# A change to a kernel

A Trainium2 kernel in raw Bass. Each change is traced through the code before it is run; then its result is given, and at the end why.

## The inputs

From the reference program:

~~~python
kernel_name = 'mk_xattn_ffn_d1_seqx_r2_272f84'
~~~

The reference program's inputs, by name, type and shape:

~~~text
x: float32 [2, 1024, 2048]
ctx_4096: float32 [2, 2048, 2048]
L0_xattn_x1_scale: float32 [1]
L0_xattn_x1_zp: float32 [1]
L0_xattn_x2_scale: float32 [1]
L0_xattn_x2_zp: float32 [1]
L0_ffn_W_base: float32 [2048, 2048]
L0_ffn_b_base: float32 [2048]
L0_ffn_W_router: float32 [8, 2048]
L0_ffn_lora_A: float32 [8, 16, 2048]
L0_ffn_lora_B: float32 [8, 2048, 16]
~~~

## The kernel

This version passes the check below. Parts that the changes do not touch are left out, as marked.

~~~python
# ... lines 1 to 6 stand in the diff
    F16 = mybir.dt.float16
    BF16 = mybir.dt.bfloat16
    U8 = mybir.dt.uint8
    U16 = mybir.dt.uint16
    I32 = mybir.dt.int32
# ... lines 12 to 18 stand in the diff
    HF = 1024
    CH = 512
    NPAIR = 8
    NI = 2 * NPAIR
# ... lines 23 to 25 left out
    KB = 1024
    ctx = ExitStack()
    with ctx:
        sem = lambda n: ctx.enter_context(nc.semaphore(n))
# ... lines 30 to 35 stand in the diff
        CS = [at(f"CS{i}", [128, HF], F32, R1 + i * 4 * KB) for i in range(4)]
        XU = [at(f"XU{i}", [128, D], U8, R1 + (16 + 2 * i) * KB) for i in range(2)]
        XV = [at(f"XV{i}", [128, KT // 2, 128, 2], U8, R1 + (20 + 2 * i) * KB) for i in range(2)]
        XR = at("XR", [128, 2, 10, HF], F32, R1 + 24 * KB)
        CU = [at(f"CU{i}", [128, HF], U8, R5 + 8 * KB + i * KB) for i in range(4)]
# ... lines 41 to 46 stand in the diff
        S0R, S1R, R2A, R2B, S4R = R0, R0 + 16 * KB, R2, R2 + 16 * KB, R4
        RB = [R1 + i * 16 * KB for i in range(4)]
        FB = {B11: fb("FB11", S0R), "B12": fb("FB12", RB[0]), B21: fb("FB21", RB[1]), B22: fb("FB22", S1R),
              T3: fb("FT3", RB[0]), T2: fb("FT2", RB[2]), T1: fb("FT1", S4R), T4: fb("FT4", RB[1])}
        WJ = at("WJ", [128, 8, 4, 128], F16, RB[3])
        HOME = {B11: RB[3], B21: S0R, T2: R2B, T1: RB[2], B22: S4R, T3: S1R, T4: RB[0]}
        HOME1 = {B11: R2B, T3: S1R, T2: RB[2], B21: S4R, B22: RB[0], T1: S0R, T4: RB[3]}
        WS = [[at(f"WS{h}{k}", [128, 8, 4, 2, 2, 64], F16, home[k]) for k in range(7)] for h, home in enumerate((HOME, HOME1))]
        FX1 = {B11: fb("FX11", R2A), B22: fb("FX22", RB[3]), B21: fb("FX21", S0R)}
        FY1 = [at(f"FY{p}", [128, 4, 4, 128], F32, (R4 + 24 * KB, R5)[p]) for p in range(2)]
        ARW = at("ARW", [128, 48, 136], F16, R2A)
# ... lines 58 to 68 stand in the diff
            n = mybir.dt.size(dt)
            for v in shape[1:]:
# ... lines 71 to 79 left out
        LN_AT = top[0]
        LN = small("LN", [128, NT, 8], F32)
        ON = small("ON", [128, 128], BF16)
        CT = small("CT", [128, 8, 2], F32)
        ST1 = small("ST1", [128, 2, 4, 6], F32)
        MV = small("MV", [128, NT, 2], F32)
        L2 = small("L2", [128, 4, NT], F32)
        JK = small("JK", [128, 1], F32)
        IO = small("IO", [128, 8], F32)
        IOI = small("IOI", [128, 8], I32)
        FS = small("FS", [128, 20], F32)
        FM = small("FM", [128, 20], F32)
        FX = small("FX", [128, 1], F32)
        FR = small("FR", [128, 32], F32)
# ... lines 94 to 98 left out
        RT = small("RT", [128, 2, 64], F32)
        HW = small("HW", [128, 2, 2, 128], F16)
# ... lines 101 to 106 stand in the diff
        z1, z2, s1, s2 = S4[:, 1:2], S4[:, 3:4], S4[:, 0:1], S4[:, 2:3]
        s_cst = sem("s_cst")
        s_k = sem("s_k")
        s_pk = sem("s_pk")
        s_dv = sem("s_dv")
# ... lines 112 to 120 left out
        s_u8 = sem("s_u8")
# ... lines 122 to 128 left out
        s_sp = [[sem(f"s_sp{h}_{t}") for t in range(NT)] for h in range(2)]
        s_br = sem("s_br")
        s_hd = sem("s_hd")
        s_bd = sem("s_bd")
# ... lines 133 to 138 stand in the diff
        s_al = sem("s_al")
        s_aw = sem("s_aw")
        s_ar = sem("s_ar")
        s_b2 = sem("s_b2")
# ... lines 143 to 148 stand in the diff
        s_wh = sem("s_wh")
        s_wl = sem("s_wl")
# ... lines 151 to 157 left out
        s_ss = sem("s_ss")
        s_hi = sem("s_hi")
        s_lo = sem("s_lo")
        s_xt = [sem(f"s_xt{i}") for i in range(7)]
        s_pe = sem("s_pe")
# ... lines 163 to 167 left out
        s_ex = sem("s_ex")
        s_mx = sem("s_mx")
# ... lines 170 to 176 stand in the diff
        x_slot = lambda t: SLOT_OF[t]
        again = lambda t: t >= 8 and SLOT_OF[t] < 8
# ... lines 179 to 181 left out
        def slots_free(eng, h, *slots):
            tiles = [max(t for t in range(NT) if SLOT_OF[t] == s) for s in slots]
            eng.wait_ge(s_b2, max(grp(t // 8, h, t % 8) for t in tiles) + 1)
            for t in tiles:
                eng.wait_ge(s_sp[h][t], 16)
        def plan(*lines):
            steps = []
            for word in " ".join(lines).split():
                kind = word.rstrip("0123456789-")
                a, _, z = word[len(kind):].partition("-")
                steps += [(kind, i) for i in range(int(a), int(z or a) + 1)]
# ... lines 193 to 207 stand in the diff
        def ctx_quantised(eng, u):
            eng.wait_ge(s_cp, C_P.index(u) + 1)
        def ctx_centred(eng, u):
            if u in K_V:
                eng.wait_ge(s_kv, K_V.index(u) + 1)
            else:
                eng.wait_ge(s_ks, K_S.index(u) + 1)
        def x_centred(eng, t, part=1):
            s, v = (s_vv, V_V) if t in V_V else (s_vs, V_S)
            eng.wait_ge(s, v.index(t) + 1 + (part if 0 in v else 0))
        def centre_x(eng, t, op, s):
            if t >= 8:
                eng.wait_ge(s_mm, grp(0, 1, t - 8) + 1)
# ... lines 221 to 236 left out
        A11, A12, A22, S1, S3, S2, S4C = range(7)
        PROD = [("P1", A11, B11, "X"), ("P2", A12, B21, "Z"), ("P6", S2, T2, "X"), ("P5", S1, T1, "X"),
# ... lines 239 to 245 left out
        PI = {q: n for n, q in enumerate(q for q in range(NI) if q != NPAIR)}
# ... lines 247 to 268 left out
        SLOT = {(0, j): j for j in range(7)}
        for i in range(1, NI):
            for j in range(7):
                SLOT[i, j] = SLOT[i - 1, j if i == NPAIR else freed(i - 1, j)[1]]
        XT_USE = {(i, j): sum(SLOT[q, m] == SLOT[i, j] for q in range(i) if q != NPAIR for m in range(7)) + 1
                  for i in range(NI) if i != NPAIR for j in range(7)}
        for j in range(7):
# ... lines 276 to 291 stand in the diff
        part_of = lambda h, blk, p, x: WS[h][blk][:, 4 * p:4 * p + 4, :, x, :, :].rearrange("p j k a b -> p (j k) (a b)")
        hi_of = lambda h, blk, p: part_of(h, blk, p, 0)
        lo_of = lambda h, blk, p: part_of(h, blk, p, 1)
        low1 = lambda blk, p: 14 + 2 * SPLIT1.index(blk) + p + 1
        sum1 = lambda blk: 4 + SUMS1.index(blk) + 1
        block = ctx.enter_context(nc.Block())
        @block.sync
        def _(sp):
            sp.dma_start(S4[:, :], sc.partition_broadcast(128)).then_inc(s_cst, 16)
            def xload(t):
                s = x_slot(t)
                if t == 0:
                    for h in range(2):
                        sp.dma_start(XR[:, h, 0, :], x[0, :, h * HF:(h + 1) * HF]).then_inc(s_x0[h], 16)
# ... lines 306 to 319 left out
            def spill_a(t):
                sp.wait_ge(s_rm, 1)
                sp.wait_ge(s_ev, grp(0, 0, t) + 1)
                sp.dma_start(x1d[t, :, 0:HF], XR[:, 0, x_slot(t), :]).then_inc(s_sp[0][t], 16)
            def spill_b(t):
                sp.wait_ge(s_ev, grp(0, 1, t) + 1)
                sp.dma_start(x1d[t, :, HF:D], XR[:, 1, x_slot(t), :]).then_inc(s_sp[1][t], 16)
# ... lines 327 to 329 left out
            def qtrans(t):
# ... lines 331 to 333 left out
                n = KT // 2 // parts
                for i in range(parts):
# ... lines 336 to 353 stand in the diff
            def oload(i, *quads):
                for e, o in quads:
# ... lines 356 to 364 left out
                    sp.dma_start(OQ[b][:, :], x1d[t, :, col:col + CH]).then_inc(s_ol[b], 16)
# ... lines 366 to 379 left out
            def rload1(q):
                blk = RAWS[q]
                ki, oj = {"B12": (0, 1), B11: (0, 0), B22: (1, 1), B21: (1, 0)}[blk]
                piece = lambda j, n: wt[16 + 8 * oj + j:16 + 8 * oj + j + n, :, 8 * ki:8 * ki + 8, :].rearrange("j p k n -> p j (k n)")
                if q == 0:
                    sp.wait_ge(s_lo, 7 * NPAIR)
                    for p in range(2):
                        sp.dma_start(FY1[p][:, :, :, :].rearrange("p j a n -> p j (a n)"), piece(4 * p, 4)).then_inc(s_wr[q], 16)
                    return
                sp.wait_ge(s_pe, PE_N[NPAIR - 1, {B11: "h", B22: "P1", B21: "P2"}[blk]])
                sp.dma_start(FX1[blk][:, :, :, :].rearrange("p j a n -> p j (a n)"), piece(0, 8)).then_inc(s_wr[q], 16)
            def ctrans(q, j):
                n = 7 * PI[q] + j
                if q == 0:
                    sp.wait_ge(s_mm, grp(1, 1, j + 1) + 1)
                else:
# ... lines 396 to 402 stand in the diff
                    sp.wait_ge(s_pe, PE_N[i - 2, "P4"])
                    sp.wait_ge(s_hs[i % 2], 16 * (i // 2))
                sp.dma_start_transpose(HT[i % 2][:, :, :, :].rearrange("p a b t -> p (a b) t"),
                                       HW[:, :, :, :].rearrange("p a b t -> p (a b t)")).then_inc(s_ht[i % 2], 16)
            def hload(i):
                sp.wait_ge(s_pe, PE_N[i - 2, "P4"])
                sp.wait_ge(s_hs[i % 2], 16 * (NPAIR // 2))
# ... lines 410 to 414 left out
                sp.dma_start(ARW[:, :, :], arwd).then_inc(s_ar, 16)
            def bload(h):
# ... lines 417 to 423 stand in the diff
            ctxr = ctxd.rearrange("b (k p e) n -> b k e p n", p=128, e=2)
            for kind, i in SYNC:
                {"X": xload, "A": lambda t: xhalf(t, 0), "B": lambda t: xhalf(t, 1), "C": cload, "T": qtrans, "F": fload, "P": spill_a, "R": spill_b, "Y": yload, "W": rload}[kind](i)
# ... lines 427 to 429 left out
            oload(0, (0, 0), (0, 1), (1, 0))
            ctrans(0, 3)
# ... lines 432 to 444 stand in the diff
                    rload1(3)
                    oload(NPAIR, (0, 0), (0, 1), (1, 0))
                    bload(1)
                    yload(NPAIR + 1)
                    oload(NPAIR, (1, 1))
                    hload(NPAIR)
                    continue
                if q is None:
# ... lines 453 to 461 stand in the diff
                        if i < NPAIR:
# ... lines 463 to 468 left out
            for b in range(7):
                sp.wait_ge(s_os[b], 16 * (NI if b == 3 else NI // 2))
        @block.gpsimd
        def _(pool):
            pool.memset(ON[:, :], 1.0)
            pool.iota(IOI[:, :], [[1, 8]], base=0, channel_multiplier=0).then_inc(s_pk, 1)
            def quantise_ctx(u):
# ... lines 476 to 479 left out
            def spill_a(t):
                pool.wait_ge(s_rm, 2)
                pool.wait_ge(s_ev, grp(1, 0, t - 8) + 1)
                pool.dma_start(x1d[t, :, 0:HF], XR[:, 0, x_slot(t), :]).then_inc(s_sp[0][t], 16)
# ... lines 484 to 494 stand in the diff
                pool.dma_start(arwd[:, 24:48, :], ALO[:, :, :]).then_inc(s_aw, 16)
            def store(i, *quads):
                for e, o in quads:
                    b = obuf(i, (e, o))
                    col = half(i) * HF + o * CH
                    pool.wait_ge(s_rd, RD_N[i, last(i, (e, o))])
                    pool.dma_start(out[2 * pair(i) + e, :, col:col + CH], OQ[b][:, :]).then_inc(s_os[b], 16)
            def hstore(i):
                pool.wait_ge(s_ht[i % 2], 16 * (i // 2 + 1))
                pool.dma_start(htd[i], HT[i % 2][:, :, :, :].rearrange("p a b t -> p (a b t)")).then_inc(s_hs[i % 2], 16)
# ... lines 505 to 529 stand in the diff
            act.wait_ge(s_pk, 1)
            act.activation(JK[:, :], ON[:, 0:1], ACT.Identity)
# ... lines 532 to 551 left out
            def cc(u):
# ... lines 553 to 559 left out
                act.activation(QC[h][:, kt, :], CU[u % 4][:, :], ACT.Identity, bias=k(C2N)).then_inc(s_ks, 1)
            def ahi(_):
                act.wait_ge(s_fs, 1)
                act.wait_ge(s_fa, 1)
                for lo, hi, c in ((0, 128, 0), (128, 136, 1)):
                    act.activation(AHI[:, 0:16, lo:hi], ARS[:, :, lo:hi], ACT.Copy, scale=SI[:, c:c + 1].bitcast(F32)).then_inc(s_ah, 1)
                act.wait_ge(s_al, 3)
                for lo, hi, c in ((0, 128, 0), (128, 136, 1)):
                    act.activation(AHI[:, 16:24, lo:hi], ARS[:, 8:16, lo:hi], ACT.Copy, scale=SI[:, c:c + 1].bitcast(F32)).then_inc(s_ah, 1)
            def norms(q):
                act.wait_ge(s_rs, 1 if pair(q) < 4 else 2)
                for e in range(2):
                    t = 2 * pair(q) + e
# ... lines 573 to 579 stand in the diff
                if j >= 3:
# ... lines 581 to 590 stand in the diff
                else:
# ... lines 592 to 597 stand in the diff
                    if blk == B11:
                        act.wait_ge(s_zs, 1)
                        act.wait_ge(s_wa, 4)
                    elif blk == B21:
                        act.wait_ge(s_wl, p + 1)
                        act.wait_ge(s_t, 2)
                    elif blk == T2:
                        act.wait_ge(s_mm, grp(1, 1, 7) + 1)
                    else:
                        act.wait_ge(s_wl, 2 * (n - 1) + p + 1)
                        act.wait_ge(s_t, 4)
                    act.activation(hi_of(0, blk, p), fp32_of(0, blk, p), ACT.Copy, scale=ZI[:, 0, 0:1].bitcast(F32)).then_inc(s_wh, 1)
            def whi1(n):
                blk = SPLIT1[n]
                for p in range(2):
# ... lines 613 to 618 left out
                    if blk == T1:
                        act.wait_ge(s_t, sum1(T4))
                        act.wait_ge(s_wl, low1(B21, p))
                    elif blk == T4:
                        act.wait_ge(s_wl, low1(T1, p))
                    else:
                        act.wait_ge(s_pe, PE_N[NPAIR - 1, {B11: "P6", T3: "P7", T2: "P5", B21: "P3", B22: "P4"}[blk]])
                    act.activation(hi_of(1, blk, p), fp32_of(1, blk, p), ACT.Copy, scale=ZI[:, 1, 0:1].bitcast(F32)).then_inc(s_wh, 1)
            def bhi(h):
                act.wait_ge(s_bl, 16 * (h + 1))
                if h == 1:
                    act.wait_ge(s_pe, PE_N[NPAIR - 1, "P4"])
                    act.wait_ge(s_zs, 2)
                act.activation(BW[:, :, 0, :], BRAW[:, :].rearrange("p (o n) -> p o n", o=2), ACT.Copy,
                               scale=ZI[:, h, 2:3].bitcast(F32)).then_inc(s_bh, 1)
            def rexp(i):
                act.wait_ge(s_nb, i + 1)
                for e in range(2):
# ... lines 637 to 657 stand in the diff
            for i in range(NI):
# ... lines 659 to 693 left out
        def _(dve):
            n_dv, n_db = [0], [0]
            def link(ins, s=s_dv, n=n_dv):
                n[0] += 1
                ins.then_inc(s, 1)
                dve.wait_ge(s, n[0])
            ts, tt, stt = dve.tensor_scalar, dve.tensor_tensor, dve.scalar_tensor_tensor
# ... lines 701 to 715 left out
            def bn(t, i, lo=0, hi=4):
                for q in range(lo, hi):
                    ins = dve.bn_stats(ST1[:, i, q, :], XR[:, q // 2, x_slot(t), q % 2 * CH:q % 2 * CH + CH])
# ... lines 719 to 735 left out
            def ln1(t):
                if t == 0:
                    for i in range(2):
                        dve.wait_ge(s_x0[i], 16)
                        ins = bn(0, 0, 2 * i, 2 * i + 2)
                else:
# ... lines 742 to 744 left out
                    for q in range(4):
                        steps(3)
                        ins = bn(t, t % 2, q, q + 1)
# ... lines 748 to 760 left out
            def evac(g):
                b, h, t = g // 16, g // 8 % 2, g % 8
                steps(len(todo))
                dve.wait_ge(s_mm, g + 1)
                xs = XR[:, h, x_slot(8 * b + t), :]
                pb = 2 * (t % 4)
                stt(xs, PS[:, pb:pb + 2, :].rearrange("p a b -> p (a b)"), k(SS), xs, ALU.mult,
                    ALU.add).then_inc(s_ev, 1)
                dve.wait_ge(s_ev, g + 1)
                bn2(8 * b + t, h).then_inc(s_b2, 1)
            def bn2(t, h):
                for q in range(2):
                    ins = dve.bn_stats(ST2[:, t, 2 * h + q, :], XR[:, h, x_slot(t), q * CH:(q + 1) * CH])
# ... lines 774 to 790 left out
            def fmax(_):
                absmax = dict(op=ALU.max, apply_absolute_value=True)
                dve.wait_ge(s_la, 16)
                dve.tensor_reduce(FS[:, 0:1], ARS[:, :, 0:128], axis=mybir.AxisListType.XY, **absmax)
                dve.tensor_reduce(FS[:, 1:2], ARS[:, :, 128:136], axis=mybir.AxisListType.XY, **absmax)
                dve.wait_ge(s_lb, 16)
# ... lines 797 to 803 stand in the diff
                link(ts(SI[:, 4:5], ei(1), -21.0, B23, ALU.add, ALU.mult))
                ts(EW[:, 0:1], ei(0), -1.0, 261.0, ALU.mult, ALU.add).then_inc(s_fs, 1)
            def alo(_):
                sc_ = lambda c: SI[:, c:c + 1].bitcast(F32)
                for i, (lo, hi) in enumerate(((0, 128), (128, 136))):
                    dve.wait_ge(s_ah, i + 1)
                    stt(ALO[:, 0:16, lo:hi], ARS[:, :, lo:hi], sc_(i), AHI[:, 0:16, lo:hi], ALU.mult, ALU.subtract).then_inc(s_al, 1)
                dve.wait_ge(s_al, 2)
                tt(ARS[:, 8:16, :], ARS[:, 8:16, :], ARS[:, 0:8, :], ALU.subtract).then_inc(s_al, 1)
                for i, (lo, hi) in enumerate(((0, 128), (128, 136))):
                    dve.wait_ge(s_ah, i + 3)
# ... lines 815 to 827 stand in the diff
                    link(tt(c(3), c(y), c(y), ALU.mult))
                    link(tt(c(3), c(3), c(0), ALU.mult))
                    link(stt(c(z), c(3), cst, c(y), ALU.add, ALU.mult))
                link(ts(c(1), c(2), -1.0 / 32, None, ALU.mult))
                stt(c(0), mean, -1.0, c(1), ALU.mult, ALU.mult).then_inc(s_rs, 1)
            def wsum(blk):
                f = lambda b: FB[b][:, :, :, :].rearrange("p a b c -> p (a b c)")
                if blk == T3:
                    dve.wait_ge(s_wr[2], 16)
                    dve.wait_ge(s_wa, 1)
                    tt(f(T3), f(B22), f("B12"), ALU.subtract).then_inc(s_t, 1)
                elif blk == T2:
                    dve.wait_ge(s_t, 1)
                    dve.wait_ge(s_wr[1], 16)
                    slots_free(dve, 0, 2, 3, 4, 5)
                    tt(f(T2), f(T3), f(B11), ALU.add).then_inc(s_t, 1)
                elif blk == T4:
                    dve.wait_ge(s_t, 2)
                    dve.wait_ge(s_wl, 4)
                    dve.wait_ge(s_wa, 4)
                    tt(f(T4), f(B21), f(T2), ALU.subtract).then_inc(s_t, 1)
                else:
                    dve.wait_ge(s_t, 2)
# ... lines 851 to 861 stand in the diff
                link(ts(EW[:, 3:4], EW[:, 1:2], 139.0, EW[:, 2:3], ALU.add, ALU.min))
                link(ts(ZI[:, h, 0:1], EW[:, 3:4], 127.0, B23, ALU.add, ALU.mult))
                link(ts(ZI[:, h, 1:2], EW[:, 3:4], -B23, 119.0 * B23, ALU.mult, ALU.add))
                link(ts(FX[:, :], EW[:, 3:4], ei(0), 6.0, ALU.add, ALU.add))
                ts(ZI[:, h, 2:3], FX[:, :], 20.0, B23, ALU.max, ALU.mult).then_inc(s_zs, 1)
            def wlo(n):
                blk = SPLIT[n]
                for p in range(2):
                    dve.wait_ge(s_wh, 2 * n + p + 1)
                    stt(lo_of(0, blk, p), fp32_of(0, blk, p), ZI[:, 0, 0:1].bitcast(F32), hi_of(0, blk, p), ALU.mult,
                        ALU.subtract).then_inc(s_wl, 1)
            def wsum1(blk):
                x = FX1[B11][:, :, :, :].rearrange("p a b c -> p (a b c)")
                b22, b21 = (FX1[b][:, :, :, :].rearrange("p a b c -> p (a b c)") for b in (B22, B21))
                if blk == T3:
                    dve.wait_ge(s_wr[0], 48)
                    dve.wait_ge(s_wr[2], 32)
                    for p in range(2):
                        y = FY1[p][:, :, :, :].rearrange("p a b c -> p (a b c)")
                        ins = tt(y, b22[:, 2048 * p:2048 * (p + 1)], y, ALU.subtract)
                elif blk == T2:
                    dve.wait_ge(s_t, sum1(T3))
                    dve.wait_ge(s_wl, low1(B11, 1))
                    for p in range(2):
                        y = FY1[p][:, :, :, :].rearrange("p a b c -> p (a b c)")
                        xp = x[:, 2048 * p:2048 * (p + 1)]
                        ins = tt(xp, y, xp, ALU.add)
                elif blk == T1:
                    dve.wait_ge(s_t, sum1(T2))
                    dve.wait_ge(s_wl, low1(B22, 1))
                    ins = tt(b22, b22, x, ALU.subtract)
                else:
                    dve.wait_ge(s_t, sum1(T1))
                    dve.wait_ge(s_wl, low1(T2, 1))
                    dve.wait_ge(s_wr[3], 32)
                    ins = tt(x, b21, x, ALU.subtract)
                ins.then_inc(s_t, 1)
            def wlo1(n):
                blk = SPLIT1[n]
                for p in range(2):
                    dve.wait_ge(s_wh, 14 + 2 * n + p + 1)
                    stt(lo_of(1, blk, p), fp32_of(1, blk, p), ZI[:, 1, 0:1].bitcast(F32), hi_of(1, blk, p), ALU.mult,
                        ALU.subtract).then_inc(s_wl, 1)
            def blo(h):
                dve.wait_ge(s_bh, h + 1)
                stt(BW[:, :, 1, :], BRAW[:, :].rearrange("p (o n) -> p o n", o=2), ZI[:, h, 2:3].bitcast(F32), BW[:, :, 0, :],
                    ALU.mult, ALU.subtract).then_inc(s_bw, 1)
            def badd(i, *quads):
# ... lines 910 to 913 left out
                for e, o in quads:
                    b = obuf(i, (e, o))
                    dve.wait_ge(s_ol[b], 16 * ouse(i, (e, o)))
                    tt(OQ[b][:, :], OQ[b][:, :], BI[:, o * CH:(o + 1) * CH], ALU.add).then_inc(s_bq, 1)
# ... lines 918 to 928 stand in the diff
                if j == S1:
                    dve.wait_ge(s_lo, 7 * PI[q] + 3)
                    ins = tt(blkof(1, 1), blkof(1, 0), blkof(1, 1), ALU.add)
                elif j == S3:
                    dve.wait_ge(s_ss, n + 1)
                    ins = tt(blkof(1, 0), blkof(0, 0), blkof(1, 0), ALU.subtract)
                elif j == S2:
                    dve.wait_ge(s_ss, n + 2)
# ... lines 937 to 943 stand in the diff
                both = lambda a, b: RT[:, :, a:b]
                hs = PS[:, 7, 0:272].rearrange("p (e n) -> p e n", e=2)
                link(dve.reduce_max(both(8, 9), hs[:, :, 128:136], AX))
                ts(both(9, 10), both(8, 9), SI[:, 4:5].bitcast(F32), -1.0, ALU.mult, ALU.mult).then_inc(s_nb, 1)
            def router(i):
# ... lines 949 to 966 left out
                for e in range(2):
                    ins = ts(r(e, 40, 48), IO[:, :], r(e, 27, 28), r(e, 25, 26), ALU.is_equal, ALU.mult)
# ... lines 969 to 971 left out
                for e in range(2):
                    ins = tt(HWF[:, e], hp(e, 0, 128).rearrange("p (e r) -> p e r", r=16),
# ... lines 974 to 979 left out
            def ev(i, *names):
                for name in names:
# ... lines 982 to 988 left out
                    elif i == 0:
# ... lines 990 to 992 left out
                    stt(OQ[ob][:, :], PS[:, bank(i, b), :], ZI[:, half(i), 1:2].bitcast(F32), OQ[ob][:, :], ALU.mult,
# ... lines 994 to 1000 stand in the diff
                {"L": ln1, "K": cc, "V": xc, "E": evac, "A": fmax, "G": fscales, "F": alo, "S": rstd2, "M": remainder}[kind](i)
            evac(24)
# ... lines 1003 to 1034 stand in the diff
            ev(0, "r2")
            wlo(4)
            router(0)
            clo(1, 2)
            csum(1, S1)
# ... lines 1040 to 1055 left out
            for i in range(1, NI):
                q = prep(i)
                if i == NPAIR - 1:
                    rmax(i)
# ... lines 1060 to 1068 stand in the diff
                    ev(i, "r3a")
                    wlo1(1)
# ... lines 1071 to 1077 left out
                if i == NPAIR:
# ... lines 1079 to 1097 left out
                    csum(q, S4C)
                    clo(q, 5)
                    ev(i, "r3b")
                    badd(i + 1, (0, 0), (0, 1), (1, 0))
                    ev(i, "r6", "r7")
# ... lines 1103 to 1122 stand in the diff
                ev(i, "r2")
# ... lines 1124 to 1133 stand in the diff
                    clo(q, 6)
                ev(i, "r3b")
                if i + 1 < NI:
# ... lines 1137 to 1139 left out
        def _(pe):
# ... lines 1141 to 1145 left out
            def p1(b, h, t, kt):
# ... lines 1147 to 1157 left out
                for c in range(2):
                    ins = pe.matmul(PS[:, 2 * (t % 4) + c, :], QT[t][:, kt, :], QC[h][:, kt, c * CH:(c + 1) * CH],
# ... lines 1160 to 1162 left out
            def remainder(b):
                flag = pe.value_load(FL[0:1, 0:1], min_val=0, max_val=1)
                with pe.If(flag < 1):
# ... lines 1166 to 1168 left out
                    for h in range(2):
                        for c in range(2):
                            for kt in range(KT):
                                ins = pe.matmul(PS[:, 2 * h + c, :], ON[:, :], QC[h][:, kt, c * CH:(c + 1) * CH],
                                                start=(kt == 0), stop=(kt == KT - 1))
                    for t in range(8):
                        for kt in range(KT):
                            ins = pe.matmul(PS[:, 4, t:t + 1], QT[t][:, kt, :], ON[:, 0:1], start=(kt == 0), stop=(kt == KT - 1))
# ... lines 1177 to 1179 left out
            def product(i, name):
                _, j, blk, b = next(p for p in PROD if p[0] == name)
# ... lines 1182 to 1194 left out
                for kt in range(8):
# ... lines 1196 to 1199 left out
                    for xi, wi in PASSES:
                        ins = pe.matmul(PS[:, bank(i, b), :], XT[SLOT[i, j]][:, xi, kt, :], WS[half(i)][blk][:, :, kt // 2, wi, kt % 2, :],
                                        start=(fresh and n == 0), stop=(n == 23 and not more), skip_group_check=not fresh)
                        n += 1
                if name == "P4":
                    ins = lora(i, 1, 0, "Y")
                ins.then_inc(s_pe, 1)
            def lora(i, e, o, b):
# ... lines 1208 to 1211 left out
                for n, (xi, wi) in enumerate(PASSES):
                    ins = pe.matmul(PS[:, bank(i, b), :], HT[i % 2][:, e, xi, :], BW[:, o, wi, :],
                                    start=False, stop=(n == 2), skip_group_check=(b == "X" or e == 1))
                return ins
            def hprod(i):
# ... lines 1217 to 1221 left out
                for e in range(2):
                    n = 0
                    for m, j in enumerate(((A11, A12), (S1, A22))[e]):
                        xt_landed(pe, i, j)
                        for kt in range(8):
                            g = ((0, 24), (8, 32), (0, 24), (16, 40))[2 * e + m]
                            for xi, wi in PASSES:
                                ins = pe.matmul(PS[:, 7, e * 136:(e + 1) * 136], XT[SLOT[i, j]][:, xi, kt, :],
# ... lines 1230 to 1250 left out
def kernel(**inputs):
# ... lines 1252 to 1256 left out
    A = f("L0_ffn_lora_A").reshape(128, 2048)
# ... lines 1258 to 1275 left out
~~~

## The check

Each version is built for the chip and then run in the instruction-level simulator with its race detector on. The run must end, and the outputs must be finite and agree with the reference within bounds. A version can fail by a data race, a semaphore race, a deadlock, NaN or inf, wrong values, a read of memory that it has not written, or a refusal by the build. The simulator fills memory that was never written with NaN and refuses most reads of bytes that still belong to an earlier tile.

## Change 1, to the kernel above

~~~diff
--- before.py
+++ after.py
@@ -1,6 +1,5 @@
 def build(nc, x, ctxd, sc, wt, ar, bt, bias, x1d, out):
     from contextlib import ExitStack
-    import concourse.bass as bass
     import concourse.mybir as mybir
     from concourse.alu_op_type import AluOpType as ALU
     F32 = mybir.dt.float32
@@ -12,7 +11,6 @@
     U32 = mybir.dt.uint32
     ACT = mybir.ActivationFunctionType
     AX = mybir.AxisListType.X
-    RMAX = bass.bass_isa.ReduceOp.max
     NT = 16
     KT = 16
     D = 2048
@@ -30,6 +28,8 @@
         at = lambda name, shape, dt, off: nc.alloc_sbuf_tensor_at(name, shape, dt, offset=int(off))
         htd = nc.dram_tensor("htd", (NPAIR, 128, 512), F16, kind="Internal").ap()
         arwd = nc.dram_tensor("arwd", (128, 48, 136), F16, kind="Internal").ap()
+        fmd = nc.dram_tensor("fmd", (128, 3), F32, kind="Internal").ap()
+        wmd = nc.dram_tensor("wmd", (2, 128), F32, kind="Internal").ap()
         R0, R2, R3, R1, R4, R5 = (o * KB for o in (8, 40, 72, 104, 168, 208))
         QC = [at(f"QC{h}", [128, KT, HF], BF16, (R0, R2)[h]) for h in range(2)]
         QT = [at(f"QT{t}", [128, KT, 128], BF16, R3 + t * 4 * KB) for t in range(8)]
@@ -41,6 +41,7 @@
         BS = at("BS", [128, D], F32, R1 + 56 * KB)
         ARS = at("ARS", [128, KT, 136], F32, R4 + 32 * KB)
         AHI = at("AHI", [128, 24, 136], F16, R1 + 56 * KB)
+        FG = at("FG", [128, 128, 3], F32, R1 + 56 * KB + 6528)
         ALO = at("ALO", [128, 24, 136], F16, R4 + 32 * KB + 8704)
         B11, T3, B21, B22, T1, T2, T4 = range(7)
         fb = lambda name, off: at(name, [128, 8, 4, 128], F32, off)
@@ -58,11 +59,11 @@
         BW = at("BW", [128, 2, 2, CH], F16, RB[1])
         BI = at("BI", [128, HF], F32, RB[1] + 4 * KB)
         BRAW = at("BRAW", [128, HF], F32, RB[1] + 8 * KB)
-        RJ = [at(f"RJ{i}", [128, CH], F32, RB[1] + (8 + 2 * i) * KB) for i in range(4)]
+        RJ = [at(f"RJ{i}", [128, CH], F32, RB[1] + (8 + 2 * i) * KB) for i in range(2)]
         Y = [at("Ya", [128, D], F32, R4 + 24 * KB), at("Yb", [128, D], F32, R5)]
         OQ = [at(f"OQ{i}", [128, CH], F32, R4 + (16 + 2 * i if i < 4 else 24 + 2 * i) * KB) for i in range(7)]
         HT = [at(f"HT{i}", [128, 2, 2, 128], F16, R4 + (38 + i) * KB) for i in range(2)]
-        NX = [at(f"NX{i}", [128, 2, HF], F16, (R5 + 8 * KB, R3)[i]) for i in range(2)]
+        NX = [at(f"NX{i}", [128, 2, HF], F16, (R5 + 8 * KB, R3, RB[1] + 12 * KB)[i]) for i in range(3)]
         XT = [at(f"XT{k}", [128, 2, 8, 128], F16, R3 + (1 + k) * 4 * KB) for k in range(7)]
         top = [R5 + 12 * KB]
         def small(name, shape, dt):
@@ -101,6 +102,7 @@
         ST2 = at("ST2", [128, NT, 4, 6], F32, ST2_AT)
         RI = small("RI", [128, 2, 8], U32)
         HWF = at("HWF", [128, 2, 8, 16], F32, LN_AT)
+        WG = [at("WG0", [128, 128], F32, LN_AT), at("WG1", [128, 128], F32, RB[1] + 8 * KB)]
         PS = ctx.enter_context(nc.psum_tensor("PS", [128, 8, CH], F32))
         RV1, RV2, C1N, C2N, E1, E2, SS, NSE1, KEE, NSE2 = range(10)
         k = lambda i: K[:, i:i + 1]
@@ -133,6 +135,7 @@
         s_la = sem("s_la")
         s_lb = sem("s_lb")
         s_fa = sem("s_fa")
+        s_fd = sem("s_fd")
         s_fr = sem("s_fr")
         s_fs = sem("s_fs")
         s_ah = sem("s_ah")
@@ -143,6 +146,7 @@
         s_rs = sem("s_rs")
         s_wr = [sem(f"s_wr{i}") for i in range(4)]
         s_wa = sem("s_wa")
+        s_wd = sem("s_wd")
         s_wm = sem("s_wm")
         s_t = sem("s_t")
         s_zs = sem("s_zs")
@@ -170,7 +174,7 @@
         s_hw = sem("s_hw")
         s_ht = [sem(f"s_ht{i}") for i in range(2)]
         s_hs = [sem(f"s_hs{i}") for i in range(2)]
-        s_rj = [sem(f"s_rj{i}") for i in range(4)]
+        s_rj = [sem(f"s_rj{i}") for i in range(2)]
         s_ra = sem("s_ra")
         s_rx = sem("s_rx")
         SLOT_OF = [0, 1, 2, 3, 4, 5, 6, 7, 0, 1, 8, 9, 2, 3, 4, 5]
@@ -193,15 +197,15 @@
             return steps
         SYNC = plan(
             "X0-3 C0-1 T0 C2-4 T1 C5 X4 T2 C6-7 T3 C8-11 X5 C12-15 T4 X6 C16-17 T5 X7 C18-21 T6 C22-24 T7 F0 C25-31",
-            "P0-1 C32 P2-3 C33 R0 P4-5 C34 R1 P6-7 C35 A8-9 C36-37 B8 C38 B9 C39-41 R2-3 C42 T8 C43 T9 C44 X10-11 R4-5 C45",
-            "A12-13 C46 B12-13 C47 T10-11 A14-15 R6-7 T12-13 C48-51 B14-15 T14-15 C52-63 Y0 W0-3")
+            "P0-1 C32 P2-3 C33 R0 P4-5 C34 R1 P6-7 C35 A8-9 C36-37 B8 C38 B9 C39 R2-3 C40-41 X10-11 C42 A12-13 T8 C43 B12-13",
+            "T9 C44 R4-5 C45 A14-15 T10 C46 B14-15 T11 C47 T12 R6-7 T13 C48-49 T14 C50 T15 C51-63 Y0 W0-3")
         VEC = plan(
             "L0-3 K0 K2-4 V2 K6 V3 L4 K9-11 L5 K12-15 E0 L6 E1 L7 E2 V6 E3-4 V7 A0 E5-7 M0 E8-9 G0 F0 E10-11",
-            "L8-9 E12-13 L10-11 E14-15 S0 L12-13 E16-17 L14-15 E18-23 M1")
+            "L8-9 E12-13 L10-13 E14-15 S0 L14-15 E16-23 M1")
         SCA = plan(
-            "U0-1 V0 K1 U2 V1 U3 K5 K7-8 U4-5 V4-5 U6 K16-17 U7 K18-35 F0 K36-41 U8 K42 U9 V8 K43 V9 K44-45 U10 K46",
-            "U11 V10 K47 V11 U12-13 V12-13 K48-49 U14 V14 U15 V15 K50-63")
-        POOL = plan("C0-31 F0 C32-39 A0 C40-63 P8-15 R8-10 M0 R11-15")
+            "U0-1 V0 K1 U2 V1 U3 K5 K7-8 U4-5 V4-5 U6 K16-17 U7 K18-33 F0 K34-41 U8 K42 U9 V8 K43 V9 U10 K44 U11",
+            "V10 K45 V11 U12 K46 U13 V12 K47 V13 U14 V14 U15 V15 K48-63")
+        POOL = plan("C0-29 F0 C30-31 H0 C32-41 A0 C42-63 P8-15 R8-10 M0 R11-15")
         C_V, C_P = ([i for kind, i in p if kind == "C"] for p in (VEC, POOL))
         K_V, K_S = ([i for kind, i in p if kind == "K"] for p in (VEC, SCA))
         V_V, V_S = ([i for kind, i in p if kind == "V"] for p in (VEC, SCA))
@@ -276,16 +280,21 @@
             XT_USE[NPAIR, j] = XT_USE[NPAIR - 1, j]
         def xt_landed(eng, i, j):
             eng.wait_ge(s_xt[SLOT[i, j]], 32 * XT_USE[i, j])
-        def staged_landed(eng, n):
-            q = [q for q in PI if PI[q] == n // 7][0]
-            xt_landed(eng, q, n % 7)
+        def reuse(eng, n):
+            if n in NX_BEFORE:
+                m = NX_BEFORE[n]
+                xt_landed(eng, [q for q in PI if PI[q] == m // 7][0], m % 7)
+            elif n == 14:
+                eng.wait_ge(s_wl, 14)
         SPLIT = [B11, B21, T2, T1, B22, T3, T4]
         SUMS = [T3, T2, T4, T1]
         RAWS = ["B12", B11, B22, B21]
         SPLIT1 = [B11, T3, T2, B21, B22, T1, T4]
         SUMS1 = [T3, T2, T1, T4]
         NU = 32
-        SCAN_AT = {(1 + c // 6, c % 6): c for c in range(NU)}
+        SCAN_AT = {(1 + c // 6, c % 6 + 1): c for c in range(NU)}
+        nxb = lambda n: n % 2 if n < 14 else n % 3
+        NX_BEFORE = {n: max(m for m in range(n) if nxb(m) == nxb(n)) for n in range(2, 7 * (NI - 1)) if n != 14}
         rows = lambda ap, p: ap[:, 4 * p:4 * p + 4]
         fp32_of = lambda h, blk, p: (FY1[p][:, :, :, :] if h and blk == T3 else rows(
             FB[blk] if not h else FX1[{T2: B11, T4: B11, T1: B22}.get(blk, blk)], p)).rearrange("p j k n -> p (j k) n")
@@ -336,18 +345,21 @@
                     sp.wait_ge(s_u8, i + 1 if t == 0 else t + 2)
                     sp.dma_start_transpose(XV[t % 2][:, i * n:(i + 1) * n].rearrange("p a t e -> p a (t e)").bitcast(U16),
                                            XU[t % 2][:, i * n * 256:(i + 1) * n * 256].bitcast(U16)).then_inc(s_xv0[i] if t == 0 else s_xv[t % 2], 16)
-            def yload(q):
-                for e in range(2):
+            def yload(q, *tiles):
+                for e in tiles or range(2):
                     t = 2 * pair(q) + e
                     if q == 0 and e == 0:
                         slots_free(sp, 1, 6, 7)
                     elif q == 0:
                         sp.wait_ge(s_aw, 32)
+                    elif q == NPAIR + 1:
+                        sp.wait_ge(s_t, sum1(T2))
+                        sp.wait_ge(s_wl, low1(T3, 1))
                     elif e == 0:
+                        sp.wait_ge(s_ss, 4 * PI[q])
+                        sp.wait_ge(s_lo, 7 * PI[q] - 1)
+                    else:
                         sp.wait_ge(s_lo, 7 * PI[q])
-                        if q == NPAIR + 1:
-                            sp.wait_ge(s_t, sum1(T2))
-                            sp.wait_ge(s_wl, low1(T3, 1))
                     for h in range(2):
                         sp.wait_ge(s_sp[h][t], 16)
                     sp.dma_start(Y[e][:, :], x1d[t]).then_inc((s_ya, s_yb)[e], 16)
@@ -396,7 +408,7 @@
                     sp.wait_ge(s_pe, PE_N[q - 1, freed(q - 1, j)[0]])
                 for e in range(2):
                     sp.wait_ge((s_hi, s_lo)[e], n + 1)
-                    sp.dma_start_transpose(XT[SLOT[q, j]][:, e], NX[n % 2][:, e, :]).then_inc(s_xt[SLOT[q, j]], 16)
+                    sp.dma_start_transpose(XT[SLOT[q, j]][:, e], NX[nxb(n)][:, e, :]).then_inc(s_xt[SLOT[q, j]], 16)
             def htrans(i):
                 sp.wait_ge(s_hw, i + 1)
                 if i >= 2:
@@ -417,7 +429,7 @@
                 if h == 0:
                     sp.wait_ge(s_wl, 14)
                 else:
-                    sp.wait_ge(s_ra, NU)
+                    sp.wait_ge(s_zs, 2)
                     sp.wait_ge(s_bq, 4 * NPAIR)
                 sp.dma_start(BRAW[:, :], bt[:, h * HF:(h + 1) * HF]).then_inc(s_bl, 16)
                 sp.dma_start(BI[:, :], bias[h * HF:(h + 1) * HF].partition_broadcast(128)).then_inc(s_bi, 16)
@@ -432,13 +444,13 @@
             ctrans(0, 4)
             arload()
             ctrans(0, 5)
+            yload(1, 0)
+            yload(1, 1)
             ctrans(0, 6)
-            yload(1)
             oload(0, (1, 1))
             for i in range(NI):
                 q = prep(i)
                 if i == NPAIR - 1:
-                    rload1(0)
                     rload1(1)
                     htrans(i)
                     rload1(2)
@@ -453,9 +465,13 @@
                     continue
                 nxt = [r for r in PI if PI[r] == PI[q] + 1]
                 for j in range(7):
+                    if j == 5 and nxt and q != NPAIR - 1:
+                        yload(nxt[0], 0)
                     if j == 6:
-                        if nxt and q != NPAIR - 1:
-                            yload(nxt[0])
+                        if q == NPAIR - 1:
+                            rload1(0)
+                        elif nxt:
+                            yload(nxt[0], 1)
                         oload(i + 1, (1, 1))
                     ctrans(q, j)
                     if j == 1:
@@ -484,11 +500,13 @@
             def spill_b(t):
                 pool.wait_ge(s_ev, grp(1, 1, t - 8) + 1)
                 pool.dma_start(x1d[t, :, HF:D], XR[:, 1, x_slot(t), :]).then_inc(s_sp[1][t], 16)
-            def allmax(to, of):
-                return pool.partition_all_reduce(to, of, 128, RMAX)
             def fmaxima(_):
                 pool.wait_ge(s_fa, 1)
-                allmax(FM[:, 0:3], FS[:, 0:3]).then_inc(s_fr, 1)
+                pool.dma_start(fmd, FS[:, 0:3]).then_inc(s_fd, 16)
+            def fspread(_):
+                pool.wait_ge(s_fd, 16)
+                pool.dma_start(FG[:, :, :].rearrange("q p c -> q (p c)"),
+                               fmd.rearrange("p c -> (p c)").partition_broadcast(128)).then_inc(s_fr, 16)
             def astore(_):
                 pool.wait_ge(s_al, 5)
                 pool.dma_start(arwd[:, 0:24, :], AHI[:, :, :]).then_inc(s_aw, 16)
@@ -505,25 +523,30 @@
             def raw_for_scale(c):
                 if c == 0:
                     pool.wait_ge(s_bw, 1)
-                elif c >= 4:
-                    pool.wait_ge(s_ra, c - 3)
-                pool.dma_start(RJ[c % 4][:, :],
-                               wt[16 + c // 2, :, c % 2 * 8:c % 2 * 8 + 8, :].rearrange("p k n -> p (k n)")).then_inc(s_rj[c % 4], 16)
+                elif c >= 2:
+                    pool.wait_ge(s_ra, c - 1)
+                pool.dma_start(RJ[c % 2][:, :],
+                               wt[16 + c // 2, :, c % 2 * 8:c % 2 * 8 + 8, :].rearrange("p k n -> p (k n)")).then_inc(s_rj[c % 2], 16)
+            def wspread(h):
+                pool.dma_start(wmd[h].rearrange("(p o) -> p o", o=1), FS[:, 8 + h:9 + h]).then_inc(s_wd, 16)
+                pool.wait_ge(s_wd, 16 * (h + 1))
+                pool.dma_start(WG[h][:, :], wmd[h].partition_broadcast(128)).then_inc(s_wm, 16)
             def wmax0(_):
-                pool.wait_ge(s_wa, 4)
-                allmax(FM[:, 4:8], FS[:, 4:8]).then_inc(s_wm, 1)
+                pool.wait_ge(s_wa, 5)
+                pool.wait_ge(s_u8, NT + 1)
+                wspread(0)
             pool.wait_ge(s_k, 1)
             for kind, i in POOL:
-                {"C": quantise_ctx, "P": spill_a, "R": spill_b, "F": fmaxima, "A": astore, "M": wmax0}[kind](i)
+                {"C": quantise_ctx, "P": spill_a, "R": spill_b, "F": fmaxima, "H": fspread, "A": astore, "M": wmax0}[kind](i)
             for i in range(NI):
-                for j in range(6):
+                for j in range(1, 7):
+                    if j == 3 and i < NPAIR:
+                        hstore(i)
                     if (i, j) in SCAN_AT:
                         raw_for_scale(SCAN_AT[i, j])
-                if i < NPAIR:
-                    hstore(i)
                 if i == NPAIR - 2:
                     pool.wait_ge(s_rx, 1)
-                    allmax(FM[:, 8:9], FS[:, 8:9]).then_inc(s_wm, 1)
+                    wspread(1)
                 store(i, (1, 1), (0, 0), (0, 1), (1, 0))
         @block.scalar
         def _(act):
@@ -573,7 +596,7 @@
                     act.wait_ge((s_ya, s_yb)[e], 16 * (PI[q] + 1))
                     act.activation(Y[e][:, :], Y[e][:, :], ACT.Identity, bias=L2[:, 0, t:t + 1],
                                    scale=L2[:, 1, t:t + 1]).then_inc(s_nm, 1)
-            WHERE = {A11: (0, 0), A12: (0, 1), A22: (1, 1), S1: (1, 1), S3: (1, 0), S2: (0, 0), S4C: (0, 1)}
+            WHERE = {A11: (0, 0), A12: (0, 1), A22: (1, 1), S1: (1, 1), S3: (1, 0), S2: (0, 0), S4C: (1, 0)}
             def chi(q, j):
                 n = 7 * PI[q] + j
                 act.wait_ge(s_nm, 2 * PI[q] + (1 if j < 2 else 2))
@@ -581,10 +604,9 @@
                     act.wait_ge(s_ss, 4 * PI[q] + j - 2)
                 if n == 1:
                     act.wait_ge(s_mm, grp(1, 1, 0) + 1)
-                if n >= 2:
-                    staged_landed(act, n - 2)
+                reuse(act, n)
                 e, h = WHERE[j]
-                act.activation(NX[n % 2][:, 0, :], Y[e][:, h * HF:(h + 1) * HF], ACT.Copy).then_inc(s_hi, 1)
+                act.activation(NX[nxb(n)][:, 0, :], Y[e][:, h * HF:(h + 1) * HF], ACT.Copy).then_inc(s_hi, 1)
             def wabs(q):
                 if q == 0:
                     slots_free(act, 0, 6, 7, 8, 9)
@@ -592,6 +614,9 @@
                     act.wait_ge(s_wa, q)
                 act.wait_ge(s_wr[q], 16)
                 act.activation(WJ[:, :, :, :], FB[RAWS[q]][:, :, :, :], ACT.Abs, accum_out=FS[:, 4 + q:5 + q]).then_inc(s_wa, 1)
+            def wtotal():
+                act.wait_ge(s_wa, 4)
+                act.activation(FS[:, 12:16], FS[:, 4:8], ACT.Identity, accum_out=FS[:, 8:9]).then_inc(s_wa, 1)
             def whi(n):
                 blk = SPLIT[n]
                 for p in range(2):
@@ -637,21 +662,22 @@
                     act.activation(RT[:, e, 0:8], PS[:, 7, e * 136 + 128:e * 136 + 136], ACT.Exp, bias=RT[:, e, 9:10],
                                    scale=SI[:, 4:5].bitcast(F32)).then_inc(s_ex, 1)
             def rabs(c):
-                act.wait_ge(s_rj[c % 4], 16 * (c // 4 + 1))
-                act.activation(RJ[c % 4][:, :], RJ[c % 4][:, :], ACT.Abs, accum_out=FR[:, c:c + 1]).then_inc(s_ra, 1)
+                act.wait_ge(s_rj[c % 2], 16 * (c // 2 + 1))
+                act.activation(RJ[c % 2][:, :], RJ[c % 2][:, :], ACT.Abs, accum_out=FR[:, c:c + 1]).then_inc(s_ra, 1)
             for kind, i in SCA:
                 {"U": xq, "V": xc, "K": cc, "F": ahi}[kind](i)
             norms(0)
             chi(0, 0)
+            chi(0, 1)
             wabs(0)
-            chi(0, 1)
+            chi(0, 2)
             wabs(1)
             wabs(2)
-            chi(0, 2)
+            chi(0, 3)
             wabs(3)
-            chi(0, 3)
+            wtotal()
+            chi(0, 4)
             whi(0)
-            chi(0, 4)
             whi(1)
             chi(0, 5)
             chi(0, 6)
@@ -797,7 +823,8 @@
                 dve.tensor_reduce(FS[:, 2:3], BS[:, :], axis=AX, **absmax).then_inc(s_fa, 1)
             ei = lambda c: EI[:, c:c + 1]
             def fscales(_):
-                dve.wait_ge(s_fr, 1)
+                dve.wait_ge(s_fr, 16)
+                link(dve.reduce_max(FM[:, 0:3], FG[:, :, :].rearrange("q p c -> q c p"), AX))
                 link(ts(EI[:, 0:3], FM[:, 0:3].bitcast(I32), 23, None, ALU.logical_shift_right))
                 link(ts(EI[:, 0:3], EI[:, 0:3], 60.0, None, ALU.max))
                 link(ts(SI[:, 0:2], EI[:, 0:2], -B23, 267.0 * B23, ALU.mult, ALU.add))
@@ -815,13 +842,16 @@
                     dve.wait_ge(s_al, 3)
                     ins = stt(ALO[:, 16:24, lo:hi], ARS[:, 8:16, lo:hi], sc_(i), AHI[:, 16:24, lo:hi], ALU.mult, ALU.subtract)
                     ins.then_inc(s_al, 1)
-            def rstd2(b):
-                c = lambda j: L2[:, j, 8 * b:8 * b + 8]
-                mean, var = (MV[:, 8 * b:8 * b + 8, j] for j in range(2))
+            def moments(b):
                 dve.wait_ge(s_b2, 16 * (b + 1))
                 for t in range(8 * b, 8 * b + 8):
                     ins = dve.bn_aggr(MV[:, t, :], ST2[:, t, :, :].rearrange("p a b -> p (a b)"))
                 link(ins)
+            def rstd2(b):
+                c = lambda j: L2[:, j, 8 * b:8 * b + 8]
+                mean, var = (MV[:, 8 * b:8 * b + 8, j] for j in range(2))
+                if b == 0:
+                    moments(b)
                 link(ts(c(0), var, EPS, None, ALU.add))
                 link(ts(c(1).bitcast(I32), c(0).bitcast(I32), -0.5, 1597463007.0, ALU.mult, ALU.add))
                 for cst, y, z in ((-3.0, 1, 2), (-12.0, 2, 1), (-768.0, 1, 2)):
@@ -851,11 +881,8 @@
                     slots_free(dve, 1, 0, 1, 2, 3)
                     tt(f(T1), f(B22), f(T2), ALU.subtract).then_inc(s_t, 1)
             def wscale(h):
-                dve.wait_ge(s_wm, h + 1)
-                if h == 0:
-                    link(dve.reduce_max(FX[:, :], FM[:, 4:8], AX))
-                else:
-                    link(dve.tensor_copy(FX[:, :], FM[:, 8:9]))
+                dve.wait_ge(s_wm, 16 * (h + 1))
+                link(dve.reduce_max(FX[:, :], WG[h][:, :], AX))
                 link(ts(ei(3), FX[:, :].bitcast(I32), 23, None, ALU.logical_shift_right))
                 link(ts(EW[:, 1:2], ei(3), 60.0, -1.0, ALU.max, ALU.mult))
                 link(tt(EW[:, 2:3], EW[:, 0:1], ei(2), ALU.subtract))
@@ -918,11 +945,10 @@
             blkof = lambda e, h: Y[e][:, h * HF:(h + 1) * HF]
             def clo(q, j):
                 n = 7 * PI[q] + j
-                e, h = {A11: (0, 0), A12: (0, 1), A22: (1, 1), S1: (1, 1), S3: (1, 0), S2: (0, 0), S4C: (0, 1)}[j]
+                e, h = {A11: (0, 0), A12: (0, 1), A22: (1, 1), S1: (1, 1), S3: (1, 0), S2: (0, 0), S4C: (1, 0)}[j]
                 dve.wait_ge(s_hi, n + 1)
-                if n >= 2:
-                    staged_landed(dve, n - 2)
-                tt(NX[n % 2][:, 1, :], blkof(e, h), NX[n % 2][:, 0, :], ALU.subtract).then_inc(s_lo, 1)
+                reuse(dve, n)
+                tt(NX[nxb(n)][:, 1, :], blkof(e, h), NX[nxb(n)][:, 0, :], ALU.subtract).then_inc(s_lo, 1)
             def csum(q, j):
                 n = 4 * PI[q]
                 dve.wait_ge(s_nm, 2 * PI[q] + 2)
@@ -937,7 +963,8 @@
                     ins = tt(blkof(0, 0), blkof(1, 1), blkof(0, 0), ALU.subtract)
                 else:
                     dve.wait_ge(s_ss, n + 3)
-                    ins = tt(blkof(0, 1), blkof(0, 1), blkof(0, 0), ALU.subtract)
+                    dve.wait_ge(s_lo, 7 * PI[q] + 5)
+                    ins = tt(blkof(1, 0), blkof(0, 1), blkof(0, 0), ALU.subtract)
                 ins.then_inc(s_ss, 1)
             def rmax(i):
                 dve.wait_ge(s_pe, PE_N[i, "h"])
@@ -994,7 +1021,7 @@
                         ALU.add).then_inc(s_rd, 1)
             def w1max():
                 dve.wait_ge(s_ra, NU)
-                dve.reduce_max(FS[:, 8:9], FR[:, :], AX).then_inc(s_rx, 1)
+                dve.reduce_max(FS[:, 9:10], FR[:, :], AX).then_inc(s_rx, 1)
             dve.wait_ge(s_pk, 1)
             dve.tensor_copy(IO[:, :], IOI[:, :])
             for kind, i in VEC:
@@ -1003,32 +1030,32 @@
             clo(0, 0)
             evac(25)
             clo(0, 1)
-            wsum(T3)
             evac(26)
+            evac(27)
             clo(0, 2)
             csum(0, S1)
-            wsum(T2)
             csum(0, S3)
-            evac(27)
+            wsum(T3)
+            evac(28)
             clo(0, 3)
             csum(0, S2)
+            wsum(T2)
+            evac(29)
+            clo(0, 4)
+            csum(0, S4C)
             wscale(0)
-            evac(28)
             wlo(0)
-            clo(0, 4)
-            evac(29)
+            evac(30)
             clo(0, 5)
-            csum(0, S4C)
             wlo(1)
-            evac(30)
+            evac(31)
             wsum(T1)
-            evac(31)
             clo(0, 6)
             wlo(2)
             ev(0, "r1")
             wsum(T4)
             wlo(3)
-            rstd2(1)
+            moments(1)
             clo(1, 0)
             clo(1, 1)
             rmax(0)
@@ -1060,9 +1087,9 @@
                     wscale(1)
                     router(i)
                     ev(i, "r1")
-                    wsum1(T3)
                     badd(i, (1, 1))
                     ev(i, "r2")
+                    wsum1(T3)
                     wlo1(0)
                     ev(i, "r4")
                     wsum1(T2)
@@ -1103,20 +1130,19 @@
                     clo(q, 6)
                     ev(i, "r5")
                     continue
-                if i < NPAIR:
-                    rmax(i)
-                else:
+                if i >= NPAIR:
                     ev(i, "r1")
                 if q is not None:
                     clo(q, 0)
                     clo(q, 1)
                 if i < NPAIR:
+                    rmax(i)
                     router(i)
                     ev(i, "r1")
+                if i == 1:
+                    rstd2(1)
                 if q is not None:
                     clo(q, 2)
-                    if i == NPAIR - 2:
-                        w1max()
                     csum(q, S1)
                     csum(q, S3)
                     clo(q, 3)
@@ -1124,10 +1150,12 @@
                 if q is not None:
                     csum(q, S2)
                     clo(q, 4)
+                    csum(q, S4C)
                 badd(i, (1, 1))
                 ev(i, "r4")
+                if i == NPAIR - 2:
+                    w1max()
                 if q is not None:
-                    csum(q, S4C)
                     clo(q, 5)
                 ev(i, "r3a")
                 if q is not None:
~~~

### Trace

1. The diff, hunk by hunk.
 - The `bass` import and `RMAX` go. DRAM `fmd`, `wmd` are new.
 - SBUF: `FG` is new. `RJ` goes from 4 to 2 buffers, `NX` from 2 to 3. `WG` takes LN's bytes and `RB[1] + 8 * KB`.
 - Semaphores: `s_fd`, `s_wd` are new, `s_rj` shrinks, and `s_fr`, `s_wm` now count by 16.
 - The SYNC, VEC, SCA and POOL plans are reordered.
 - `reuse`, `nxb`, `NX_BEFORE` replace `staged_landed`. `SCAN_AT` moves to j 1..6.
 - `yload` splits by tile. `rload1(0)` moves to q=7, j=6. `bload(1)` waits on `s_zs`.
 - Pool gets DMA broadcasts and an earlier `hstore`. Scalar gets `wtotal`.
 - Vector: S4C now lands in block (1,0), `moments` is split out, and the order changes.

2. `FG` bytes. It starts at R1+56K+6528 and takes 128·3·4 = 1536 bytes, ending at 8064 of the 8192 before R4. `AHI` takes 24·136·2 = 6528, so they only touch. `FG` lies over `BS` and XR h0 slot 9. `BS` is last read by the reduce that raises `s_fa`, and `fmaxima` waits for that. The read in `fscales` precedes `s_fs`, `ahi`, `s_al` 5 and the `s_aw` stores. The wait in `xload(10)` is left out, but `AHI` in the same slots needs that later point too.

3. Does DRAM order the maxima? `fmd` is written with `s_fd` 16, Pool waits for 16, then reads it. `wspread(h)` waits `s_wd` at 16 and 32 likewise. The Trainium skill, on DMA, asks for exactly the full completion count before a dependent DMA. `FG` viewed "q c p" gives [128,3], matching `FM[:, 0:3]`. All operands are SBUF or DRAM.

4. Could the Pool plan block? `fmaxima` after C29 needs A0, which follows E0-4; those need context units 0-15 only. C30-31 then run, and `fspread` comes after them. G0 follows E8-9, which need K16-31; SCA has K18-33 before `F0`. `astore` after C41 needs `s_al` 5, fed by `ahi` and `alo`. C40-41 are loaded before X10-11, C42 after, and Pool's C42 follows `astore`. No cycle.

5. The x plan. A12-13 use slots 2, 3, h=0, spilled by P2-3; B12-13 follow R2-3, which need E10-11. L10-13 follow E12-13. T12 needs U12, which needs L12; E14 follows L13 and R6 follows T12. B14-15 follow R4-5, which need E12-13. T15 needs U15 after V14 and T14. Everything points backwards.

6. `WG[0]` is 512 bytes over `LN` (16·8·4 = 512), leaving `ON` alone. `wmax0` waits for `s_u8` 17, matching `t + 2` at t=15. It also waits for `s_wa` 5, which comes behind `chi(0, 3)`, so behind `csum(0, S1)` and Vector's M1. `HWF` comes only in `router(0)`, after `wscale(0)`.

7. `wtotal` waits for `s_wa` 4, then sums four columns into `FS[:, 8:9]`. The bound is the sum of four rather than their maximum, thus at most four times larger. The fp16 scale loses up to about two exponent steps and the hi/lo pair has room. `w1max` fills column 9, which `wspread(1)` reads after `s_rx`.

8. `NX[2]` is RB[1]+12K to 16K; `RJ` now ends at 12K. FB B21/T4 owned it, and n=14 waits `s_wl` 14, the last low split. Trips: n=2 waits for 0; n=15 has buffer 0, before it 12; n=16 waits for 13; n=17 for 14; n=55 for 52. Both Scalar and Vector call `reuse`. The wait of 32 per use covers both transposes. Closed.

9. `RJ`: c=2 waits `s_ra` 1, c=31 waits 30, the reader of c-2 each time. `rabs` waits 16·(c//2+1), up to 256 for 31. `WG[1]` overlays `RJ0` and `BRAW`. `s_rx` follows all 32 `rabs`, and `bload(1)` waits `s_zs` 2, raised after the read of `WG[1]`.

10. S4C overwrites (1,0), which held S3. It waits `s_lo` 7·PI+5, the fifth low part (S3); that low waited for its high. In the start code and the main branch `clo(q, 4)` precedes it. For i=0 and i=8 some lines are left out; the printed i=8 has `clo(q, 5)` next.

11. `yload` e=0 at PI=p waits `s_ss` 4p and `s_lo` 7p-1: previous sums finished and S2 split. S4C's remaining read is in Y[1], for which e=1 waits 7p. Placed before `ctrans(q, 5)`, it needs nothing beyond what that transpose awaits, except the sum already ahead of `clo(q, 5)`. q=9 keeps only `s_t` and `s_wl`, which imply `s_wr[0]` 48 and hence `s_lo` 56. `rload1(0)` before `ctrans(7, 6)` waits 56, the same count as that transpose.

12. Can Vector hang with `clo(q, 0)`, `clo(q, 1)` ahead of `rmax(i)`? That needs `chi` before `rexp(i)` on Scalar, whose loop is left out. The i=0 code, unchanged, already has `clo(1, 0)`, `clo(1, 1)`, `rmax(0)` and passes, so the Scalar loop permits this at i=0.

13. Does `hstore` at j=3 block Pool? It waits for `htrans(i)`, so for `router(i)` and `rexp(i)`. Raws at j 1, 2 are issued first. `chi(q, 3)` needs a sum after the router, so `rexp` precedes it. Where Scalar places `rabs` for j=3 and j=6 is left out. c=30, 31 sit at (6,1), (6,2), before `w1max`, which now stands before `clo(q, 5)`.

14. Start order: `chi(0, 2)` needs `ctrans(0, 0)`, with lo 1 and group 25, which needs evac 21. `wsum(T3)` needs `s_wa` 1, raised before `chi(0, 2)`. `wscale(0)` needs Pool past R10, so evac 26. `whi(1)` needs `s_t` 2 from `wsum(T2)`, now ahead of `wscale`. No cycle. `rstd2(1)` at i=1 precedes any norm whose pair is 4 or more if pairs follow q; `moments(1)` keeps the read of ST2 early.

15. Weighing. No printed line yields a fault. The riskiest access is S4C written over S3 in Y[1], closed by `dve.wait_ge(s_lo, 7 * PI[q] + 5)`. The residual risk is a hang in the unprinted Scalar loop. The forecast is a pass.

Verdict before the run: it passes the check (chance of passing: 80 in 100).

### Result

The version passed the check. It also gave the right result on a Trainium2 chip.

## Why change 1 passed

A near version failed with a data race:

~~~text
RaceCondition: Single-core race (core 0)
READ(WG1_159) without proper synchronization with prior op WRITE(FX11_100) that updates s_wr1 to 32, but this READ only waited on s_wr1 >= 16. The prior op is SDMA packets on HWDGE queue of SP (qSPDynamicHW) engines 0,1,2,3,4,5,6,7,8,9,10,11,12,13,14,15 (#299 on engine 0).
Prior Instruction I-908 :  SP DMACopy wait:S[s_pe]>=78 out=[dt.float32@FX11_100_set:[[4096, 128], [512, 8], [1, 512]]] in=[dt.float32@wt_set+2097152:[[1024, 128], [131072, 8], [1, 512]]] queue=qSPDynamicHW mode=Copy oob_is_err=True cce_op=AluOpType.bypass single_packet=False ant_dge_precooked=True  update:S[s_wr1]+=16
[cut]
~~~

From that version to this one:

~~~diff
--- before.py
+++ after.py
@@ -103,5 +103,5 @@
         RI = small("RI", [128, 2, 8], U32)
         HWF = at("HWF", [128, 2, 8, 16], F32, LN_AT)
-        WG = [at("WG0", [128, 128], F32, LN_AT), at("WG1", [128, 128], F32, R2A + 13056)]
+        WG = [at("WG0", [128, 128], F32, LN_AT), at("WG1", [128, 128], F32, RB[1] + 8 * KB)]
         PS = ctx.enter_context(nc.psum_tensor("PS", [128, 8, CH], F32))
         RV1, RV2, C1N, C2N, E1, E2, SS, NSE1, KEE, NSE2 = range(10)
@@ -430,5 +430,5 @@
                     sp.wait_ge(s_wl, 14)
                 else:
-                    sp.wait_ge(s_ra, NU)
+                    sp.wait_ge(s_zs, 2)
                     sp.wait_ge(s_bq, 4 * NPAIR)
                 sp.dma_start(BRAW[:, :], bt[:, h * HF:(h + 1) * HF]).then_inc(s_bl, 16)
~~~

The easiest place to break is the new 512-byte `WG1`, which must borrow bytes already in use.

In the near version it sits at `R2A + 13056`, just past `ARW` (48·136·2 = 13056 bytes). `FX11` starts at R2A and is 16384 bytes, so it covers `WG1`. `rload1(1)` waits only for `s_pe`, the "h" product of i = 7. `wscale(1)` runs after `rmax(7)`, which waits for that same product. The reload and the read of `WG1` are therefore unordered. The message names this pair: `WRITE(FX11_100)` raises `s_wr1` to 32, while the reader had waited for only 16.

The passing version puts `WG1` at `RB[1] + 8 * KB`, over `RJ0` and `BRAW`.
- Before its write, Pool waits for `s_rx`, which follows `s_ra` 32, so every `rabs` is done.
- After its read, the next writer of the bytes is `bload(1)`, held by `sp.wait_ge(s_zs, 2)`. `wscale(1)` raises that count only after its linked `reduce_max` of `WG[1]`.

The old `s_ra` wait by itself would not cover that read, because the read comes later. The unchanged wait for `s_bq` 32 does cover it, since the last of those counts comes from `badd(7, (1, 1))`, which follows `wscale(1)` on Vector. The move of `WG1` is therefore what removes the race, and `s_zs` 2 states the order directly; the new place with the old waits was not run. The rule comes from the message and the code: with no barrier or explicit drain between, a reload of bytes that a compute engine reads must wait for a count that shows the last read of the bytes complete.

The trace in hindsight. The forecast was right. Step 9 decided it: it names the overlay of `WG[1]` on `RJ0` and `BRAW`, the `s_rx` order before the write and `s_zs` 2 after the read. Step 15 ranked S4C as riskiest instead, an access that step 10 closes correctly with low count 7·PI+5. Steps 2, 10, 12, 13 and 14 rested partly on left-out lines: the wait in `xload(10)`, parts of Vector's order, Scalar's loop and the pair order. Step 7's claim that the hi/lo pair has room was asserted, not computed. The check and the chip run settle the doubts about a hang and about accuracy for the inputs used.

To carry over. When a broadcast buffer is overlaid on reused SBUF, list every later load into those bytes and check that each waits for a count raised after the buffer's last read, not merely after the data that fed it.
